# A change to a kernel

A Trainium2 kernel in raw Bass. Each change is traced through the code before it is run; then its result is given, and at the end why.

## The inputs

From the reference program:

~~~python
kernel_name = 'mk_perceiver_d1_seqx_r4_670a15'
~~~

The reference program's inputs, by name, type and shape:

~~~text
x: float32 [4, 256, 256]
ctx_1024: float32 [4, 4096, 256]
L0_xattn_w1_w: float32 [256, 256]
L0_xattn_w1_b: float32 [256]
L0_xattn_w2_w: float32 [256, 512]
L0_xattn_w2_b: float32 [256]
L0_attn_q_w: float32 [256, 256]
L0_attn_q_b: float32 [256]
L0_attn_k_w: float32 [256, 256]
L0_attn_k_b: float32 [256]
L0_attn_v_w: float32 [256, 256]
L0_attn_v_b: float32 [256]
L0_attn_o_w: float32 [256, 256]
L0_attn_o_b: float32 [256]
L0_ffn_gate_w: float32 [8, 256]
L0_ffn_wg: float32 [8, 1024, 256]
L0_ffn_wu: float32 [8, 1024, 256]
L0_ffn_wd: float32 [8, 256, 1024]
~~~

## The kernel

This version passes the check below. Parts that the changes do not touch are left out, as marked.

~~~python
import concourse.bass as bass
from concourse import mybir
from contextlib import ExitStack
# ... lines 4 to 9 stand in the diff
P = 128
BATCH, NTOK, D = 4, 256, 256
KEYS = 4096
TOK = BATCH * NTOK
TILES = TOK // P
TPB = NTOK // P
DUOS = TILES // 2
DC = D // P
KT = KEYS // P
BANK = 512
TPG = BANK // P
CHUNKS = KEYS // BANK
PIECES = KEYS // BANK
PAIR = 2
PAIRS = KT // PAIR
HEADS, DH, WIN = 16, 16, 64
HPC = P // DH
# ... lines 27 to 34 stand in the diff
NMAT = 3
MATGROUPS = MAT // BANK
SLOT_TILES = (TOK * TOPK + E * (P - 1)) // P
SLOTS = SLOT_TILES * P
ROW = D + 2
RESULTS = TOK * TOPK
WARM = 8
EPS = 1e-5
LOWEST = -3.0e38
MASKED = -1.0e30
FIRST = 1
# ... lines 46 to 49 left out
WAITING = BESIDE * CHUNKS // MATGROUPS
GPB_ACT = GPB - MATGROUPS
def perceiver(nc, x, ctx, w1_w, w1_b, w2_w, w2_b, q_w, q_b, k_w, k_b, v_w, v_b, o_w, o_b,
              gate_w, wg, wu, wd, out):
    stack = ExitStack()
    with stack:
        def sb(name, cols, dt=F32):
            return stack.enter_context(nc.sbuf_tensor(name, [P, cols], dt))
        def sem(name):
            return stack.enter_context(nc.semaphore(name))
# ... lines 60 to 62 left out
        region_a = sb("region_a", 2 * KT * D)
        region_s = sb("region_s", TPB * KEYS)
        region_w = sb("region_w", 4 * MAT)
        def cut(region, widths):
            at, parts = 0, []
            for w in widths:
                parts.append(region[:, at:at + w])
                at += w
            assert at <= region.shape[1], (at, region.shape)
            return parts
        ctx_sb = [region_a[:, n * KT * D:(n + 1) * KT * D].rearrange("p (t d) -> p t d", t=KT) for n in range(2)]
        scores = [region_s[:, n * KEYS:(n + 1) * KEYS] for n in range(TPB)]
        w_nat0, w_nat1, w_turn0, w_turn1 = cut(region_w, [MAT] * 4)
        w_nat, w_turn = [w_nat0, w_nat1], [w_turn0, w_turn1]
        xn_f, xnT_f, w1T_f, w1_nat, w2_nat, q_nat, k_nat, v_nat, o_nat = cut(
            region_s, [TILES * D, DC * TOK, DC * D, DC * D, DC * 2 * D, DC * D, DC * D, DC * D, DC * D])
# ... lines 79 to 95 stand in the diff
        rows = [r.rearrange("p (t d) -> p t d", t=TILES) for r in (rows0, rows1)]
        x3n = rows[0][:, :, 0:D]
        x3nT = x3nT_f.rearrange("p (c n) -> p c n", c=DC)
        hid = [x3nT_f[:, n * INNER:(n + 1) * INNER] for n in range(2)]
        xg0, xg1, hidT0, hidT1, yt0, yt1, silu0, silu1 = cut(region_w, [ROW] * 2 + [INNER] * 2 + [D] * 2 + [INNER] * 2)
        xg, hidT, yt, silu = [xg0, xg1], [hidT0, hidT1], [yt0, yt1], [silu0, silu1]
        y_f = region_a[:, 0:2 * TILES * D]
# ... lines 103 to 105 left out
        bfT_t = sb("bfT", DC * TOK)
        bfT = bfT_t[:, :].rearrange("p (c n) -> p c n", c=DC)
        def two_parts(name, cols):
            return [stack.enter_context(nc.sbuf_tensor(f"{name}_{part}", [P, cols], F32R)) for part in ("high", "low")]
# ... lines 110 to 113 left out
        bf_hi, bf_lo = [t[:, 2 * DC * BANK:].rearrange("p (n c k) -> p n c k", n=2, c=DC) for t in wide_parts]
# ... lines 115 to 120 left out
        vwT = sb("vwT", DC * D)[:, :].rearrange("p (c n) -> p c n", c=DC)
        owT = sb("owT", DC * D)[:, :].rearrange("p (c n) -> p c n", c=DC)
        gwT = sb("gwT", DC * E)[:, :].rearrange("p (c e) -> p c e", c=DC)
        ident = sb("ident", P)
# ... lines 125 to 131 stand in the diff
        qbc = sb("qb_cols", DC)
        kbc = sb("kb_cols", DC)
        b2r = sb("b2_rows", D)
        vbr = sb("vb_rows", D)
# ... lines 136 to 141 left out
        cmax = sb("chunk_max", TPB * CHUNKS)[:, :].rearrange("p (t c) -> p t c", t=TPB)
        nmax = sb("neg_max", TPB)
        lpart = sb("piece_sums", TPB * PIECES)[:, :].rearrange("p (t c) -> p t c", t=TPB)
# ... lines 145 to 153 stand in the diff
        ties = ties_f.rearrange("p (t e f) -> p t e f", t=TILES, e=E)
        lower_i = sb("lower_i", E * E)[:, :].rearrange("p (e f) -> p e f", e=E)
        place = sb("place", TILES * E)[:, :].rearrange("p (t e) -> p t e", t=TILES)
# ... lines 157 to 169 left out
        before = sb("chosen_before", TILES * E)[:, :].rearrange("p (t e) -> p t e", t=TILES)
# ... lines 171 to 174 left out
        first = sb("first_tile", E)
# ... lines 176 to 179 left out
        psum = stack.enter_context(nc.psum_tensor("psum", [P, 8 * BANK], F32))
        bank = [psum[:, n * BANK:(n + 1) * BANK] for n in range(8)]
# ... lines 182 to 187 left out
        ctx_loaded = [[sem(f"ctx_loaded{n}_{q}") for q in range(4)] for n in range(2)]
        w_loaded = [sem(f"w_loaded{n}") for n in range(2)]
        w_stored = [sem(f"w_stored{n}") for n in range(2)]
# ... lines 191 to 197 left out
        scores_done, scores_out = sem("scores_done"), sem("scores_out")
        max_ready, exp_done = sem("max_ready"), sem("exp_done")
        probs_turned, probsT_high, probsT_ready = sem("probs_turned"), sem("probsT_high"), sem("probsT_ready")
        pv_done = sem("pv_done")
        w_turned, w_out, waiting_out = sem("w_turned"), sem("w_out"), sem("waiting_out")
        oT_ready = sem("oT_ready")
# ... lines 204 to 212 stand in the diff
        p3_done, p3_act = sem("p3_done"), sem("p3_act")
        lm_ready, gate_exp = sem("lm_ready"), sem("gate_exp_done")
        chosen_ready, counts_done, ranks_done = sem("chosen_ready"), sem("counts_done"), sem("ranks_done")
# ... lines 216 to 226 left out
        hid_turned, hidT_ready = sem("hid_turned"), sem("hidT_ready")
        y_done, y_ready = sem("y_done"), sem("y_ready")
        y_stored = [sem(f"y_stored{n}") for n in range(2)]
# ... lines 230 to 237 stand in the diff
                 (k_nat.rearrange("p (c n) -> p c n", c=DC), k_w.rearrange("(c p) n -> p c n", p=P)),
                 (v_nat.rearrange("p (c n) -> p c n", c=DC), v_w.rearrange("(c p) n -> p c n", p=P)),
                 (o_nat.rearrange("p (c n) -> p c n", c=DC), o_w.rearrange("(c p) n -> p c n", p=P))]
        biases = [(vbr[:, :], v_b.rearrange("(a n) -> a n", a=1).broadcast_to([P, D])),
                  (obr[:, :], o_b.rearrange("(a n) -> a n", a=1).broadcast_to([P, D]))]
        for c in range(DC):
            biases.append((gwT[:, c, :], gate_w[:, c * P:(c + 1) * P].rearrange("e p -> p e")))
        biases += [(cols[:, :], b.rearrange("(c p) -> p c", p=P)) for cols, b in ((qbc, q_b), (kbc, k_b))]
# ... lines 246 to 248 left out
        def _(sp):
# ... lines 250 to 253 left out
            with nc.allow_non_contiguous_dma(reason="a small column, once"):
                for (dst, src), loaded in zip(small, [w1_loaded, b1_loaded, w2_loaded, b2_loaded] + [small_loaded] * (len(small) - 4)):
                    sp.dma_start(dst, src).then_inc(loaded, 16)
            def load_ctx(b, n, quarters):
                src = ctx[bass.ds(b, 1)].rearrange("a (p t) d -> p (a t) d", p=P)
                for q in quarters:
                    t = slice(q * KT // 4, (q + 1) * KT // 4)
                    sp.dma_start(ctx_sb[n][:, t, :], src[:, t, :]).then_inc(ctx_loaded[n][q], 16)
            def load_piece(b, k):
                e = b * EPB + k // NMAT
                m = k % NMAT
                if m < 2:
                    src = (wg, wu)[m][bass.ds(e, 1)].rearrange("a (c p) n -> p (a c) n", p=P)
                    dst = w_nat[k % 2].rearrange("p (c n) -> p c n", c=IC)
                else:
                    src = wd[bass.ds(e, 1)].rearrange("a (c p) n -> p (a c) n", p=P)
                    dst = w_nat[k % 2].rearrange("p (c n) -> p c n", c=DC)
                sp.dma_start(dst, src).then_inc(w_loaded[k % 2], 16)
            def store_piece(b, k):
# ... lines 273 to 276 left out
                else:
                    sp.wait_ge(w_out, b * GPB_ACT + (k + 1 - (k > WAITING)) * MATGROUPS + FIRST)
                sp.dma_start(wt_dram[bass.ds(e, 1), :, m * MAT:(m + 1) * MAT].rearrange("a p n -> p (a n)"),
                             w_turn[k % 2]).then_inc(w_stored[k % 2], 16)
# ... lines 281 to 356 left out
        def _(pool):
            for room in rooms:
                pool.sem_inc(room, FIRST)
            nc.gpsimd.memset(zeros, 0.0).then_inc(consts, 1)
# ... lines 361 to 364 left out
            nc.gpsimd.memset(ident[:, :], 0.0).then_inc(pool_step, 1)
            nc.gpsimd.memset(mask[0][:, :], 0.0).then_inc(pool_step, 1)
            nc.gpsimd.memset(mask[1][:, :], 0.0).then_inc(pool_step, 1)
            nc.gpsimd.memset(head_rows[:, :], 1.0).then_inc(pool_step, 1)
# ... lines 369 to 380 left out
            for t in range(TPB):
                nc.gpsimd.affine_select(out=mask[t][:, :], in_=mask[t][:, :], compare_op=ALU.is_ge, fill=MASKED, base=t * P - KEY0[t],
                                        pattern=[[-1, SEEN[t]]], channel_multiplier=1).then_inc(pool_step, 1)
            nc.gpsimd.affine_select(out=head_rows[:, :], in_=head_rows[:, :], compare_op=ALU.is_ge, fill=0.0, base=0,
                                    pattern=[[-DH, HPC]], channel_multiplier=1).then_inc(pool_step, 1)
            pool.wait_ge(pool_step, 8)
            for t in range(TPB):
                nc.gpsimd.affine_select(out=mask[t][:, :], in_=mask[t][:, :], compare_op=ALU.is_ge, fill=MASKED, base=WIN - t * P + KEY0[t],
                                        pattern=[[1, SEEN[t]]], channel_multiplier=-1).then_inc(consts, 1)
# ... lines 390 to 395 stand in the diff
                    b = i * 2 + n
                    if n == 0:
                        pool.wait_ge(scores_done, i * (2 * TPB * CHUNKS) + FIRST)
                        for m in range(2):
                            nc.gpsimd.tensor_copy(bf_hi[:, m], bfT[:, :, bass.ds(i * (2 * NTOK) + m * NTOK, NTOK)]).then_inc(queries_high, 1)
                    for g in range(0, PAIRS, 2):
                        if g == 0:
                            pool.wait_ge(scores_done, b * (TPB * CHUNKS) + TPB * CHUNKS + FIRST)
                            for q in range(4):
                                pool.wait_ge(ctx_loaded[n][q], i * 16 + 16)
                        elif g >= 4:
                            pool.wait_ge(pv_done, b * PAIRS + g - 3 + FIRST)
                        if g == 0 or g >= 4:
                            nc.gpsimd.tensor_tensor(pool_pause[:, g:g + 1], zeros[:, 0:1], zeros[:, 0:1], ALU.add)
                        nc.gpsimd.tensor_copy(val_hi[:, g % 4], ctx_sb[n][:, g * PAIR:(g + 1) * PAIR, :]).then_inc(val_high[0], 1)
            pool.wait_ge(pv_done, BATCH * PAIRS + FIRST)
# ... lines 412 to 451 stand in the diff
            pool.wait_ge(rows_ready, TOPK + 2)
            pool.wait_ge(probs_written, TOPK)
            pool.wait_ge(zero_stored, 16)
            for n in range(TOPK):
                pool.wait_ge(slots_ready, n + 1)
                for t in range(TILES):
                    pool.indirect_dma_start(
                        out=xg_dram, out_offset=bass.IndirectOffsetOnAxis(ap=slot[n][:, t:t + 1], axis=0),
                        in_=rows[n][:, t, :], in_offset=None).then_inc(scattered[n], 16)
            def store_results(j, n, before):
# ... lines 462 to 466 left out
                nc.gpsimd.tensor_tensor(pool_pause[:, 0:1], zeros[:, 0:1], zeros[:, 0:1], ALU.add).then_inc(paused, 1)
# ... lines 468 to 477 left out
        def _(act):
            def deviation(k, s):
                two = slice(2 * s, 2 * s + 2)
                act.wait_ge(var_ready, k * DUOS + s + 1)
                nc.scalar.activation(sd[:, two], mv[:, two, 1], ACT.Sqrt, bias=eps_c[:, :]).then_inc(sd_ready, 1)
            def turned_norm(k, dst, banks, done, at, out):
                deviation(k, 0)
                for s in range(DUOS):
                    if s + 1 < DUOS:
                        deviation(k, s + 1)
                    act.wait_ge(done, at + s)
                    copy(dst[:, :, 2 * s * P:(2 * s + 2) * P], bank[banks[s]].rearrange("p (c n) -> p c n", c=DC)).then_inc(out, 1)
            def copy(dst, src):
                return nc.scalar.activation(dst, src, ACT.Copy)
# ... lines 492 to 500 left out
            for s in range(4):
                act.wait_ge(setup_done, 8 + s)
                kc, half = s // 2, s % 2
                nc.scalar.activation(bfT[:, kc, half * BANK:(half + 1) * BANK], bank[(2, 7, 0, 1)[s]], ACT.Identity,
                                     bias=b1c[:, kc:kc + 1], scale=float(D) ** -0.5).then_inc(setup_act, 1)
# ... lines 506 to 509 left out
            with act.Fori(0, BATCH // 2) as i:
                for n in range(2):
                    b = i * 2 + n
                    def expert_out(g):
                        k = g // MATGROUPS
                        if g % MATGROUPS == 0:
                            act.wait_ge(w_stored[k % 2], b * (16 * PPB // 2) + 16 * (k // 2) + FIRST)
                        act.wait_ge(w_turned, b * GPB + g + 1 + FIRST)
                        copy(w_turn[k % 2][:, (g % MATGROUPS) * BANK:(g % MATGROUPS + 1) * BANK], bank[4 + g % 2]).then_inc(w_out, 1)
                    def ctx_out(ch):
                        for c in range(DC):
                            act.wait_ge(ctx_turned, b * (CHUNKS * DC) + (ch * DC + c + 1))
                            if c == 0 and ch < 2:
                                act.wait_ge(pv_done, b * PAIRS + FIRST)
                            elif c == 0:
                                act.wait_ge(scores_done, b * (CHUNKS * TPB) + (ch - 1) * TPB + FIRST)
                            copy(ctxT_hi[:, ch % 2, c, :], bank[c]).then_inc(ctxT_high, 1)
                    def probs(k):
                        for t in range(TPB):
                            part = scores[t][:, k * (KEYS // PIECES):(k + 1) * (KEYS // PIECES)]
                            nc.scalar.activation(part, part, ACT.Exp, bias=nmax[:, t:t + 1],
                                                 accum_out=lpart[:, t, k:k + 1]).then_inc(exp_done, 1)
                    def values_high(g):
                        if g >= 4:
                            act.wait_ge(pv_done, b * PAIRS + g - 3 + FIRST)
                        copy(val_hi[:, g % 4], ctx_sb[n][:, g * PAIR:(g + 1) * PAIR, :]).then_inc(val_high[1], 1)
# ... lines 536 to 541 left out
                    act.wait_ge(max_ready, b * TPB + TPB)
                    act.wait_ge(x1_ready, b + FIRST)
                    probs(0)
                    values_high(1)
                    for g in range(PAIRS):
                        act.wait_ge(probs_turned, b * PAIRS + g + 1 + FIRST)
                        act.wait_ge(pv_done, b * PAIRS + max(g - 1, 0) + FIRST)
                        copy(pT_hi[:, g % 2], bank[g % 2].rearrange("p (k n) -> p k n", k=PAIR)).then_inc(probsT_high, 1)
                        if g % 2 == 0 and g // 2 + 1 < PIECES:
                            probs(g // 2 + 1)
                        elif g % 2 == 1 and g + 2 < PAIRS:
                            values_high(g + 2)
                    for g in range(BESIDE * CHUNKS + MATGROUPS, GPB):
# ... lines 555 to 582 stand in the diff
                copy(rows[1][:, t, 0:D], x3n[:, t, :]).then_inc(rows_ready, 1)
            act.wait_ge(lm_ready, 1)
            nc.scalar.activation(ex, ex, ACT.Exp).then_inc(gate_exp, 1)
            nc.scalar.activation(act_pause[:, :], zeros[:, 0:1], ACT.Silu)
            def group_of(n, g):
                return w_up[n].rearrange("p (m c n) -> p m c n", m=2, c=DC)[:, g // 2, :, g % 2 * BANK:(g % 2 + 1) * BANK]
            def high(n, g):
                copy(w_hi[:, g % 3], group_of(n, g)).then_inc(high_ready, 1)
            def tile_step(j, n, first=False, last=False):
# ... lines 592 to 595 left out
                nc.scalar.activation(silu[n][:, 0:BANK], bank[0], ACT.Silu).then_inc(silu_ready, 1)
                act.wait_ge(g_done, j * 2 + 2)
                nc.scalar.activation(silu[n][:, BANK:INNER], bank[1], ACT.Silu).then_inc(silu_ready, 1)
# ... lines 599 to 605 left out
            def tile_hidT(j, n):
                for half in range(2):
                    act.wait_ge(hid_turned, j * 2 + half + 1)
                    copy(hidT[n][:, half * BANK:(half + 1) * BANK], bank[4 + half]).then_inc(hidT_ready, 1)
# ... lines 610 to 620 left out
        def _(dve):
            step = [0]
            def then(ins):
                step[0] += 1
                ins.then_inc(dve_step, 1)
                dve.wait_ge(dve_step, step[0])
# ... lines 627 to 649 left out
            for s in range(4):
                dve.wait_ge(setup_done, 12 + s)
                part = xr[:, 2 * s:2 * s + 2, :]
# ... lines 653 to 659 left out
            with dve.Fori(0, BATCH // 2) as i:
                for n in range(2):
# ... lines 662 to 677 left out
                    for ch in range(CHUNKS):
                        if ch + 1 < CHUNKS:
                            ctx_low(ch + 1)
                        for t in range(TPB):
                            dve.wait_ge(scores_done, b * (CHUNKS * TPB) + (ch * TPB + t + 1) + FIRST)
                            nc.vector.tensor_scalar(scores[t][:, ch * BANK:(ch + 1) * BANK], bank[2 + t], 1.0, LOWEST, ALU.mult, ALU.max,
                                                    accum_out=cmax[:, t, ch:ch + 1]).then_inc(scores_out, 1)
# ... lines 685 to 687 left out
                    def waiting_piece(g):
                        if g == 0:
                            dve.wait_ge(w_stored[WAITING % 2], b * (16 * PPB // 2) + 16 * (WAITING // 2) + FIRST)
                        at = WAITING * MATGROUPS + g
                        dve.wait_ge(w_turned, b * GPB + at + 1 + FIRST)
                        nc.vector.tensor_copy(w_turn[WAITING % 2][:, g * BANK:(g + 1) * BANK], bank[4 + at % 2]).then_inc(waiting_out, 1)
                    def values_low(g):
                        dve.wait_ge(val_high[g % 2], b * (PAIRS // 2) + g // 2 + 1)
                        nc.vector.tensor_tensor(val_lo[:, g % 4], ctx_sb[n][:, g * PAIR:(g + 1) * PAIR, :], val_hi[:, g % 4].bitcast(F32),
                                                ALU.subtract).then_inc(val_ready, 1)
                    def probs_low(g):
                        dve.wait_ge(probsT_high, b * PAIRS + g + 1)
                        nc.vector.tensor_tensor(pT_lo[:, g % 2], bank[g % 2].rearrange("p (k n) -> p k n", k=PAIR), pT_hi[:, g % 2].bitcast(F32),
                                                ALU.subtract).then_inc(probsT_ready, 1)
# ... lines 702 to 712 left out
                    dve.wait_ge(exp_done, b * (TPB * PIECES) + TPB * PIECES)
                    then_b(nc.vector.tensor_reduce(lsum[:, :], lpart, axis=X_AXIS, op=ALU.add), 1)
                    then_b(nc.vector.reciprocal(linv[:, :], lsum[:, :]), 2)
                    dve.wait_ge(pv_done, b * PAIRS + PAIRS + FIRST)
# ... lines 717 to 720 left out
                    for t in range(TPB):
                        part = xr[:, bass.ds(b * TPB + t, 1), :].rearrange("p a d -> p (a d)")
                        last = nc.vector.scalar_tensor_tensor(out=part, in0=bank[6][:, t * D:(t + 1) * D], scalar=linv[:, t:t + 1], in1=part,
                                                              op0=ALU.mult, op1=ALU.add)
                    last.then_inc(x1_ready, 1)
            step[0] += BATCH * PER
            dve.wait_ge(x1_ready, BATCH + FIRST)
            dve.wait_ge(probs_turned, BATCH * PAIRS + FIRST)
            layer_norm(1, x2n, lambda s: None)
# ... lines 730 to 791 stand in the diff
                then(nc.vector.tensor_tensor(part, part, bank[s].rearrange("p (t d) -> p t d", t=2), ALU.add))
            layer_norm(2, x3n, output)
            dve.wait_ge(p3_done, 5)
            then(nc.vector.tensor_copy(lo, bank[4][:, 0:TILES * E].rearrange("p (t e) -> p t e", t=TILES)))
            def over_e(col):
                return col.rearrange("p (t a) -> p t a", a=1).broadcast_to([P, TILES, E])
            then(nc.vector.tensor_reduce(lmax[:, :], lo, axis=X_AXIS, op=ALU.max))
            nc.vector.tensor_tensor(ex, lo, over_e(lmax[:, :]), ALU.subtract).then_inc(lm_ready, 1)
            other = lo.rearrange("p t (a f) -> p t a f", a=1).broadcast_to([P, TILES, E, E])
            own = lo.rearrange("p t (e a) -> p t e a", a=1).broadcast_to([P, TILES, E, E])
            nc.vector.tensor_tensor(above, other, own, ALU.is_gt)
# ... lines 803 to 808 left out
            nc.vector.tensor_scalar(chosen, place, float(TOPK) - 0.5, None, ALU.is_lt).then_inc(chosen_ready, 1)
# ... lines 810 to 814 left out
            nc.vector.tensor_reduce(csum[:, :], chosen.rearrange("p t e -> p e t"), axis=X_AXIS, op=ALU.add).then_inc(sums_ready, 1)
# ... lines 816 to 825 left out
            for n in range(TOPK):
                nc.vector.tensor_tensor(rows[n][:, :, D], psel[n][:, :], ginv[:, :], ALU.mult).then_inc(probs_written, 1)
# ... lines 828 to 856 left out
            def tile_hid(j, n):
                for half in range(2):
                    dve.wait_ge(silu_ready, j * 2 + half + 1)
                    dve.wait_ge(u_done, j * 2 + half + 1)
                    cols = slice(half * BANK, (half + 1) * BANK)
# ... lines 862 to 899 left out
        def _(pe):
# ... lines 901 to 924 left out
            for s in range(4):
                kc, half = s // 2, s % 2
# ... lines 927 to 944 left out
            with pe.Fori(0, BATCH // 2) as i:
                for n in range(2):
# ... lines 947 to 969 left out
                    def turn_expert(g):
# ... lines 971 to 977 left out
                        for q in range(TPG):
                            if k % NMAT < 2:
                                src = w_nat[k % 2].rearrange("p (c n) -> p c n", c=IC)[:, TPG * (gq % 2) + q, (gq // 2) * P:(gq // 2 + 1) * P]
                            else:
                                ic = 2 * gq + q // 2
                                src = w_nat[k % 2].rearrange("p (c n) -> p c n", c=DC)[:, q % 2, ic * P:(ic + 1) * P]
# ... lines 984 to 994 left out
                    def turn_probs(g):
# ... lines 996 to 1001 left out
                        for k in range(PAIR):
                            for t in range(TPB):
                                at = k * NTOK + t * P
                                last = turn(bank[g % 2][:, at:at + P], scores[t][:, (g * PAIR + k) * P:(g * PAIR + k + 1) * P])
                        last.then_inc(probs_turned, 1)
                    def weigh(g):
                        pe.wait_ge(val_ready, b * PAIRS + g + 1)
                        pe.wait_ge(probsT_ready, b * PAIRS + g + 1 + FIRST)
                        if g == 0:
                            pe.wait_ge(x1_ready, b + FIRST)
# ... lines 1012 to 1017 left out
                        last.then_inc(pv_done, 1)
# ... lines 1019 to 1031 left out
            pe.wait_ge(x1_ready, BATCH + FIRST)
            pe.wait_ge(w_out, BATCH * GPB_ACT + FIRST)
            def project(s):
                half, w, hc = s // (2 * DC), (qwT, kwT)[s // DC % 2], s % DC
                if s >= 4:
                    pe.wait_ge(p2_act, s - 3)
                for c in range(DC):
                    last = nc.tensor.matmul(bank[(4 + s) % 8], w[:, c, hc * P:(hc + 1) * P], x2nT[:, c, half * BANK:(half + 1) * BANK],
                                            start=c == 0, stop=c == DC - 1)
                last.then_inc(proj_done, 1)
            for s in range(DUOS):
                turn_two(1, s, x2n, bank[s]).then_inc(p2_done, 1)
                if s >= 1:
                    pe.wait_ge(p2_act, 2)
                    project(s - 1)
            pe.wait_ge(p2_act, 4)
# ... lines 1048 to 1109 stand in the diff
                        last = nc.tensor.matmul(bank[s][:, t * D:(t + 1) * D], headsT[:, c, (2 * s + t) * P:(2 * s + t + 1) * P],
                                                owT[:, c, :], start=c == 0, stop=c == DC - 1)
                last.then_inc(p2c_done, 1)
# ... lines 1113 to 1138 left out
            def turn_hid(j, n):
# ... lines 1140 to 1142 left out
                for half in range(2):
                    for k in range(TPG):
                        at = (half * TPG + k) * P
                        last = turn(bank[4 + half][:, k * P:(k + 1) * P], hid[n][:, at:at + P])
                    last.then_inc(hid_turned, 1)
            def tile_up(j, n):
                for g in range(2 * DC):
# ... lines 1150 to 1156 left out
                    for c in range(DC):
                        cols = slice(c * P, (c + 1) * P)
# ... lines 1159 to 1165 left out
            def tile_down(j, n, arrived):
# ... lines 1167 to 1169 left out
                for ic in range(IC):
                    if ic % TPG == 0:
                        pe.wait_ge(hidT_ready, j * 2 + ic // TPG + 1)
                    at = ic * D
# ... lines 1174 to 1212 left out
~~~

## The check

Each version is built for the chip and then run in the instruction-level simulator with its race detector on. The run must end, and the outputs must be finite and agree with the reference within bounds. A version can fail by a data race, a semaphore race, a deadlock, NaN or inf, wrong values, a read of memory that it has not written, or a refusal by the build. The simulator fills memory that was never written with NaN and refuses most reads of bytes that still belong to an earlier tile.

## Change 1, to the kernel above

~~~diff
--- before.py
+++ after.py
@@ -4,6 +4,7 @@
 F32 = mybir.dt.float32
 F32R = mybir.dt.float32r
 I32 = mybir.dt.int32
+BF16 = mybir.dt.bfloat16
 ALU = mybir.AluOpType
 ACT = mybir.ActivationFunctionType
 X_AXIS = mybir.AxisListType.X
@@ -27,8 +28,13 @@
 SEEN = [P, P + WIN]
 KEY0 = [0, P - WIN]
 UNITS = [(t, hc) for t in range(2) for hc in range(DC)]
-GROUPS = [HPC * (t + 1) // 4 for t, _ in UNITS]
-GROUP0 = [sum(GROUPS[:u]) for u in range(len(UNITS))]
+QUAD = 32
+QUADS = P // QUAD
+SIDES = 2
+GROUPS = [SIDES * (t + 1) for t, _ in UNITS]
+WORK = [(b, u) for b in range(BATCH) for u in range(len(UNITS))]
+LOOK = 3
+GROUP0 = [sum(GROUPS[v] for _, v in WORK[:n]) for n in range(len(WORK) + 1)]
 E, INNER, TOPK = 8, 1024, 2
 IC = INNER // P
 MAT = D * INNER // P
@@ -79,17 +85,16 @@
         xn = xn_f.rearrange("p (t d) -> p t d", t=TILES)
         xnT = xnT_f.rearrange("p (c n) -> p c n", c=DC)
         w1T = w1T_f.rearrange("p (c n) -> p c n", c=DC)
-        qT_f, kT_f, v_f, x2nT_f, sl0, sl1, sl2, sl3 = cut(region_a, [DC * TOK] * 4 + [HPC * P] * 2 + [HPC * NTOK] * 2)
-        qT, kT, x2nT = [r.rearrange("p (c n) -> p c n", c=DC) for r in (qT_f, kT_f, x2nT_f)]
-        v_tok = v_f.rearrange("p (t d) -> p t d", t=TILES)
+        qT_f, k_side_f, x2nT_f, sl0, sl1, sl2, sl3 = cut(region_a, [DC * TOK, SIDES * DC * TOK, DC * TOK] + [HPC * P] * 2 + [HPC * NTOK] * 2)
+        qT, x2nT = [r.rearrange("p (c n) -> p c n", c=DC) for r in (qT_f, x2nT_f)]
+        k_side = k_side_f.rearrange("p (a c n) -> p a c n", a=SIDES, c=DC)
         local = [s.rearrange("p (h k) -> p h k", h=HPC) for s in (sl0, sl1, sl2, sl3)]
         x2n_f, pT_f, _, headsT_f = cut(region_s, [TILES * D, 4 * BANK, DC * TOK, DC * TOK])
         pT = pT_f.rearrange("p (r k n) -> p r k n", r=4, k=TPG)
         x2n = x2n_f.rearrange("p (t d) -> p t d", t=TILES)
-        q_own0, q_own1, v_own_f = cut(region_w, [HPC * P, HPC * P, TPB * DC * HPC * (P + DH)])
+        v_wide_f, = cut(region_w, [TILES * HEADS * QUAD])
+        v_wide = v_wide_f.rearrange("p (t h n) -> p t h n", t=TILES, h=HEADS)
         headsT = headsT_f.rearrange("p (c n) -> p c n", c=DC)
-        q_own = [s.rearrange("p (h n) -> p h n", h=HPC) for s in (q_own0, q_own1)]
-        v_own = v_own_f.rearrange("p (t c n) -> p t c n", t=TPB, c=DC)
         w_up = [region_a[:, n * 2 * MAT:(n + 1) * 2 * MAT] for n in range(2)]
         w_down = [region_a[:, (4 + n) * MAT:(5 + n) * MAT] for n in range(2)]
         rows0, rows1, x3nT_f = cut(region_s, [TILES * ROW] * 2 + [DC * TOK])
@@ -125,7 +130,10 @@
         no_row = sb("no_row", ROW)
         zeros = no_row[:, 0:D + 1]
         mask = [sb(f"mask{t}", SEEN[t]) for t in range(TPB)]
+        ident_b = sb("ident_bf16", P, BF16)
+        mask_b = [sb(f"mask{t}_bf16", SIDES * SEEN[t], BF16) for t in range(TPB)]
         head_rows = sb("head_rows", HPC)
+        side = sb("side_rows", SIDES)
         earlier = sb("earlier", P)
         ones = sb("ones", P)
         b1c = sb("b1_cols", DC)
@@ -145,9 +153,10 @@
         lsum = sb("sums", TPB)
         linv = sb("inv_sums", TPB)
         oT = sb("cross_outT", DC * NTOK)[:, :].rearrange("p (c n) -> p c n", c=DC)
-        hmax, hbias, hsum, hinv = [sb(name, len(UNITS) * HPC)[:, :].rearrange("p (u h) -> p u h", u=len(UNITS))
-                                   for name in ("head_max", "head_bias", "head_sum", "head_inv")]
-        pause, act_pause, pool_pause = sb("pause", 1), sb("act_pause", 1), sb("pool_pause", PAIRS)
+        hmax, hsum, hinv = [sb(name, len(UNITS) * HPC)[:, :].rearrange("p (u h) -> p u h", u=len(UNITS))
+                            for name in ("head_max", "head_sum", "head_inv")]
+        pause, kb_even = sb("pause", 1), sb("kb_even", DC)
+        act_pause, pool_pause = sb("act_pause", 1), sb("pool_pause", PAIRS)
         lo = sb("logits", TILES * E)[:, :].rearrange("p (t e) -> p t e", t=TILES)
         above_f, ties_f, cmp23_f = cut(region_w[:, 4 * MAT - 2048:4 * MAT], [TILES * E * E] * 2 + [SLOT_TILES * (E - 1)])
         above = above_f.rearrange("p (t e f) -> p t e f", t=TILES, e=E)
@@ -204,9 +213,9 @@
         fused_done, x1_ready = sem("fused_done"), sem("x1_ready")
         p2_done, proj_done, p2_act, p2_dve = sem("p2_done"), sem("proj_done"), sem("p2_act"), sem("p2_dve")
         zeroed = sem("zeroed")
-        q_ready, v_ready = sem("q_ready"), sem("v_ready")
-        local_done, row_max, bias_ready, local_exp = sem("local_done"), sem("row_max"), sem("bias_ready"), sem("local_exp")
-        inv_ready, normed = sem("inv_ready"), sem("normed")
+        masks_ready, sides_ready, k_odd = sem("masks_ready"), sem("sides_ready"), sem("k_odd")
+        local_done, row_max, less_max, local_exp = sem("local_done"), sem("row_max"), sem("less_max"), sem("local_exp")
+        row_sum, inv_ready, normed = sem("row_sum"), sem("inv_ready"), sem("normed")
         local_turned, localT_ready, localpv_done = sem("local_turned"), sem("localT_ready"), sem("localpv_done")
         heads_ready = sem("heads_ready")
         p2c_done = sem("p2c_done")
@@ -230,8 +239,18 @@
         y_loaded = [sem(f"y_loaded{n}") for n in range(TILES)]
         paused = sem("paused")
         out_ready, out_stored = sem("out_ready"), sem("out_stored")
-        rooms = [w_turned, pv_done, scores_done, local_done, localpv_done, probs_turned, *w_stored, local_turned,
-                 probsT_ready, scores_out, w_out, x1_ready, row_max, localT_ready, heads_ready]
+        rooms = [w_turned, pv_done, scores_done, probs_turned, *w_stored, probsT_ready, scores_out, w_out, x1_ready]
+        def seen_scores(u):
+            t = UNITS[u][0]
+            return psum[:, 0:QUADS * BANK].rearrange("p (j n) -> p j n", j=QUADS)[:, :, 0:SIDES * SEEN[t]].rearrange(
+                "p j (a k) -> p j a k", a=SIDES)
+        def seen_local(u):
+            t = UNITS[u][0]
+            return local[u][:, :, KEY0[t]:KEY0[t] + SEEN[t]]
+        def by_quad(part):
+            return part.rearrange("p (j a) k -> p j a k", a=SIDES)
+        def over_keys(cols, u):
+            return cols.rearrange("p (h a) -> p h a", a=1).broadcast_to([P, HPC, SEEN[UNITS[u][0]]])
         small = [(w1_nat.rearrange("p (c n) -> p c n", c=DC), w1_w.rearrange("(c p) n -> p c n", p=P)),
                  (w2_nat.rearrange("p (c n) -> p c n", c=DC), w2_w.rearrange("(c p) n -> p c n", p=P)),
                  (q_nat.rearrange("p (c n) -> p c n", c=DC), q_w.rearrange("(c p) n -> p c n", p=P)),
@@ -390,6 +409,10 @@
             nc.gpsimd.affine_select(out=head_rows[:, :], in_=head_rows[:, :], compare_op=ALU.is_ge, fill=0.0, base=DH - 1,
                                     pattern=[[DH, HPC]], channel_multiplier=-1).then_inc(consts, 1)
             pool.wait_ge(consts, N_CONST)
+            nc.gpsimd.tensor_copy(ident_b[:, :], ident[:, :]).then_inc(masks_ready, 1)
+            for t in range(TPB):
+                nc.gpsimd.tensor_copy(mask_b[t][:, :].rearrange("p (a k) -> p a k", a=SIDES),
+                                      mask[t][:, :].rearrange("p (a k) -> p a k", a=1).broadcast_to([P, SIDES, SEEN[t]])).then_inc(masks_ready, 1)
             pool.wait_ge(setup_act, 11)
             with pool.Fori(0, BATCH // 2) as i:
                 for n in range(2):
@@ -412,40 +435,15 @@
             pool.wait_ge(w_turned, BATCH * GPB + FIRST)
             for n in range(2):
                 pool.wait_ge(w_stored[n], 16 * E * NMAT // 2 + FIRST)
-            nc.gpsimd.memset(v_own_f, 0.0).then_inc(zeroed, 1)
+            nc.gpsimd.memset(v_wide_f, 0.0).then_inc(zeroed, 1)
             for hc in range(DC):
                 nc.gpsimd.memset(local[DC + hc][:, :, 0:KEY0[1]], 0.0).then_inc(zeroed, 1)
             pool.dma_start(xg_dram.rearrange("(t p) d -> p t d", p=P),
                            no_row[:, :].rearrange("p (a d) -> p a d", a=1).broadcast_to([P, SLOT_TILES, ROW])).then_inc(zero_stored, 16)
-            pool.wait_ge(p2_act, 4 + DC)
-            def local_queries(b, u):
-                t, hc = UNITS[u]
-                src = qT[:, hc, bass.ds(b * NTOK + t * P, P)].rearrange("p (a n) -> p a n", a=1).broadcast_to([P, HPC, P])
-                own = head_rows[:, :].rearrange("p (h a) -> p h a", a=1).broadcast_to([P, HPC, P])
-                nc.gpsimd.tensor_tensor(q_own[u % 2], src, own, ALU.mult).then_inc(q_ready, 1)
-            def local_norm(b, u):
-                t = UNITS[u][0]
-                pool.wait_ge(inv_ready, b * len(UNITS) + u + 1)
-                part = local[u][:, :, KEY0[t]:KEY0[t] + SEEN[t]]
-                nc.gpsimd.tensor_tensor(part, part, hinv[:, u, :].rearrange("p (h a) -> p h a", a=1).broadcast_to([P, HPC, SEEN[t]]),
-                                        ALU.mult).then_inc(normed, 1)
-            def local_batch(b, more):
-                for u in range(len(UNITS)):
-                    if u < 3 or more:
-                        local_norm(b if u < 3 else b + 1, (u + 1) % 4)
-                    if u < 1 or more:
-                        pool.wait_ge(local_done, b * len(UNITS) + u + 2 + FIRST)
-                        local_queries(b if u < 1 else b + 1, (u + 3) % 4)
-            local_queries(0, 0)
-            local_queries(0, 1)
-            local_norm(0, 0)
-            pool.wait_ge(local_done, 1 + FIRST)
-            local_queries(0, 2)
-            pool.wait_ge(p2_act, 4 + 3 * DC)
-            with pool.Fori(0, BATCH - 1) as b:
-                local_batch(b, True)
-            local_batch(BATCH - 1, False)
-            pool.wait_ge(localpv_done, BATCH * len(UNITS) + FIRST)
+            for n, (b, u) in enumerate(WORK):
+                pool.wait_ge(inv_ready, n + 1)
+                nc.gpsimd.tensor_tensor(seen_local(u), seen_local(u), over_keys(hinv[:, u, :], u), ALU.mult).then_inc(normed, 1)
+            pool.wait_ge(localpv_done, len(WORK))
             for n in range(TOPK):
                 nc.gpsimd.iota(rows[n][:, :, D + 1], pattern=[[P * TOPK, TILES]], base=n, channel_multiplier=TOPK,
                                allow_small_or_imprecise_dtypes=True).then_inc(rows_ready, 1)
@@ -555,28 +553,38 @@
                         expert_out(g)
             turned_norm(1, x2nT, range(DUOS), p2_done, 1, p2_act)
             act.wait_ge(biases_loaded, 16 * len(biases))
+            act.wait_ge(sides_ready, 1 + DC)
             for s in range(4 * DC):
                 act.wait_ge(proj_done, s + 1)
-                half, (dst, bias), c = s // (2 * DC), ((qT, qbc), (kT, kbc))[s // DC % 2], s % DC
-                nc.scalar.activation(dst[:, c, half * BANK:(half + 1) * BANK], bank[(4 + s) % 8], ACT.Identity,
-                                     bias=bias[:, c:c + 1]).then_inc(p2_act, 1)
-            def local_softmax(b, u):
-                t = UNITS[u][0]
-                act.wait_ge(bias_ready, b * len(UNITS) + u + 1)
-                for h in range(HPC):
-                    part = local[u][:, h, KEY0[t]:KEY0[t] + SEEN[t]]
-                    last = nc.scalar.activation(part, part, ACT.Exp, bias=hbias[:, u, h:h + 1], scale=float(DH) ** -0.5,
-                                                accum_out=hsum[:, u, h:h + 1])
-                last.then_inc(local_exp, 1)
-            def local_batch(b, more):
-                for u in range(len(UNITS)):
-                    if u < 2 or more:
-                        local_softmax(b if u < 2 else b + 1, (u + 2) % 4)
-            local_softmax(0, 0)
-            local_softmax(0, 1)
-            with act.Fori(0, BATCH - 1) as b:
-                local_batch(b, True)
-            local_batch(BATCH - 1, False)
+                half, c = s // (2 * DC), s % DC
+                cols = slice(half * BANK, (half + 1) * BANK)
+                if s // DC % 2 == 0:
+                    nc.scalar.activation(qT[:, c, cols], bank[(4 + s) % 8], ACT.Identity, bias=qbc[:, c:c + 1]).then_inc(p2_act, 1)
+                else:
+                    nc.scalar.activation(k_side[:, 0, c, cols], bank[(4 + s) % 8], ACT.Identity, bias=kb_even[:, c:c + 1],
+                                         scale=side[:, 0:1]).then_inc(p2_act, 1)
+            def local_softmax(n):
+                b, u = WORK[n]
+                act.wait_ge(less_max, n + 1)
+                nc.scalar.activation(seen_local(u), seen_local(u), ACT.Exp, scale=float(DH) ** -0.5).then_inc(local_exp, 1)
+            def local_evict(n):
+                b, u = WORK[n]
+                for g in range(GROUPS[u]):
+                    at = GROUP0[n] + g
+                    act.wait_ge(local_turned, at + 1)
+                    copy(pT[:, at % 4], bank[4 + at % 2].rearrange("p (k n) -> p k n", k=TPG)).then_inc(localT_ready, 1)
+            def local_out(n):
+                b, u = WORK[n]
+                t, hc = UNITS[u]
+                act.wait_ge(localpv_done, n + 1)
+                copy(headsT[:, hc, b * NTOK + t * P:b * NTOK + (t + 1) * P], bank[6 + n % 2][:, 0:P]).then_inc(heads_ready, 1)
+            for n in range(LOOK):
+                local_softmax(n)
+            for n in range(len(WORK)):
+                local_evict(n)
+                local_out(n)
+                if n + LOOK < len(WORK):
+                    local_softmax(n + LOOK)
             turned_norm(2, x3nT, range(DUOS), p3_done, 1, p3_act)
             for half in range(2):
                 t = slice(half * TPG, (half + 1) * TPG)
@@ -730,62 +738,54 @@
             dve.wait_ge(xn_ready, 2 * TILES)
             dve.wait_ge(biases_loaded, 16 * len(biases))
             then(nc.vector.tensor_tensor(xr, xr, obr[:, :].rearrange("p (a d) -> p a d", a=1).broadcast_to([P, TILES, D]), ALU.add))
-            def local_values(b):
-                dve.wait_ge(localpv_done, b * len(UNITS) + FIRST)
-                for t in range(TPB):
-                    dst = v_own[:, t].rearrange("p c (h n) -> p (c h) n", h=HPC)[:, :, 0:DH]
-                    last = nc.vector.tensor_copy(dst, v_tok[:, bass.ds(b * TPB + t, 1), :].rearrange("p a (h n) -> p (a h) n", n=DH))
-                last.then_inc(v_ready, 1)
-            def local_max(b, u):
-                t = UNITS[u][0]
-                dve.wait_ge(local_done, b * len(UNITS) + u + 1 + FIRST)
-                wide = P if t == 0 else NTOK
-                nc.vector.memset(pause[:, 0:1], 0.0)
-                for h in range(HPC):
-                    at = (u * HPC * P if t == 0 else 0) + h * wide
-                    last = nc.vector.tensor_tensor_reduce(
-                        out=local[u][:, h, KEY0[t]:KEY0[t] + SEEN[t]], in0=psum[:, at:at + SEEN[t]], in1=mask[t][:, :],
-                        scale=1.0, scalar=LOWEST, op0=ALU.add, op1=ALU.max, accum_out=hmax[:, u, h:h + 1])
-                last.then_inc(row_max, 1)
-                dve.wait_ge(row_max, b * len(UNITS) + u + 1 + FIRST)
-                nc.vector.tensor_scalar(hbias[:, u, :], hmax[:, u, :], -float(DH) ** -0.5, None, ALU.mult).then_inc(bias_ready, 1)
-            def local_inv(b, u):
-                dve.wait_ge(local_exp, b * len(UNITS) + u + 1)
+            then(nc.vector.tensor_reduce(side[:, :], head_rows[:, :].rearrange("p (j a) -> p a j", a=SIDES), axis=X_AXIS, op=ALU.add))
+            nc.vector.tensor_copy(pause[:, :], zeros[:, 0:1]).then_inc(sides_ready, 1)
+            for c in range(DC):
+                nc.vector.tensor_tensor(kb_even[:, c:c + 1], kbc[:, c:c + 1], side[:, 0:1], ALU.mult).then_inc(sides_ready, 1)
+            def odd_keys(s):
+                half, c = s // (2 * DC), s % DC
+                dve.wait_ge(p2_act, 4 + s + 1)
+                nc.vector.tensor_scalar(k_side[:, 1, c, half * BANK:(half + 1) * BANK], bank[(4 + s) % 8], kbc[:, c:c + 1], side[:, 1:2],
+                                        ALU.add, ALU.mult).then_inc(k_odd, 1)
+            for s in (2, 3, 6, 7):
+                odd_keys(s)
+            def local_max(n):
+                b, u = WORK[n]
+                dve.wait_ge(local_done, n + 1)
+                nc.vector.tensor_reduce(hmax[:, u, :], seen_scores(u), axis=X_AXIS, op=ALU.max).then_inc(row_max, 1)
+                if n >= len(UNITS):
+                    dve.wait_ge(local_turned, GROUP0[n - len(UNITS) + 1])
+                dve.wait_ge(row_max, n + 1)
+                nc.vector.tensor_tensor(by_quad(seen_local(u)), seen_scores(u), by_quad(over_keys(hmax[:, u, :], u)),
+                                        ALU.subtract).then_inc(less_max, 1)
+            def local_sum(n):
+                b, u = WORK[n]
+                dve.wait_ge(local_exp, n + 1)
+                nc.vector.tensor_reduce(hsum[:, u, :], seen_local(u), axis=X_AXIS, op=ALU.add).then_inc(row_sum, 1)
+                dve.wait_ge(row_sum, n + 1)
                 nc.vector.reciprocal(hinv[:, u, :], hsum[:, u, :]).then_inc(inv_ready, 1)
-            def local_evict(b, u, groups):
-                for g in groups:
-                    at = GROUP0[u] + g
-                    dve.wait_ge(local_turned, b * sum(GROUPS) + at + 1 + FIRST)
-                    nc.vector.tensor_copy(pT[:, at % 4], bank[4 + at % 2].rearrange("p (k n) -> p k n", k=TPG)).then_inc(localT_ready, 1)
-            def local_out(b, u):
-                t, hc = UNITS[u]
-                dve.wait_ge(localpv_done, b * len(UNITS) + u + 1 + FIRST)
-                nc.vector.tensor_copy(headsT[:, hc, bass.ds(b * NTOK + t * P, P)], bank[6 + u % 2][:, 0:P]).then_inc(heads_ready, 1)
-            def local_batch(b, more):
-                for u in range(len(UNITS)):
-                    local_evict(b, u, range(2))
-                    if u < 3 or more:
-                        local_inv(b if u < 3 else b + 1, (u + 1) % 4)
-                    if u < 2 or more:
-                        local_max(b if u < 2 else b + 1, (u + 2) % 4)
-                    local_evict(b, u, range(2, GROUPS[u]))
-                    local_out(b, u)
-                if more:
-                    local_values(b + 1)
-            local_max(0, 0)
-            local_max(0, 1)
-            local_inv(0, 0)
-            for s in range(4):
+            def values(s):
                 dve.wait_ge(proj_done, 4 * DC + s + 1)
-                nc.vector.tensor_tensor(v_tok[:, 2 * s:2 * s + 2, :], bank[(4 + 4 * DC + s) % 8].rearrange("p (t d) -> p t d", t=2),
-                                        vbr[:, :].rearrange("p (a d) -> p a d", a=1).broadcast_to([P, 2, D]),
-                                        ALU.add).then_inc(p2_dve, 1)
-            dve.wait_ge(p2_dve, 4)
+                src = bank[(4 + 4 * DC + s) % 8].rearrange("p (t h d) -> p t h d", t=2, d=DH)
+                add = vbr[:, :].rearrange("p (a h d) -> p a h d", a=1, d=DH).broadcast_to([P, 2, HEADS, DH])
+                for a in range(SIDES):
+                    last = nc.vector.tensor_tensor(v_wide[:, 2 * s:2 * s + 2, a::SIDES, a * DH:(a + 1) * DH],
+                                                   src[:, :, a::SIDES, :], add[:, :, a::SIDES, :], ALU.add)
+                last.then_inc(p2_dve, 1)
             dve.wait_ge(zeroed, 1 + DC)
-            local_values(0)
-            with dve.Fori(0, BATCH - 1) as b:
-                local_batch(b, True)
-            local_batch(BATCH - 1, False)
+            local_max(0)
+            values(0)
+            values(1)
+            local_max(1)
+            local_sum(0)
+            values(2)
+            values(3)
+            local_max(2)
+            for n in range(len(WORK)):
+                if n + 1 < len(WORK):
+                    local_sum(n + 1)
+                if n + LOOK < len(WORK):
+                    local_max(n + LOOK)
             def output(s):
                 dve.wait_ge(p2c_done, s + 1)
                 part = xr[:, 2 * s:2 * s + 2, :]
@@ -1048,62 +1048,74 @@
             for s in range(DUOS - 1, 4 * DC):
                 project(s)
             pe.wait_ge(p2_act, 4 + 4 * DC)
-            def local_score(b, u):
+            def local_score(n):
+                b, u = WORK[n]
                 t, hc = UNITS[u]
-                pe.wait_ge(q_ready, b * len(UNITS) + u + 1)
-                pe.wait_ge(row_max, b * len(UNITS) + (0 if u == 1 else u) + FIRST)
-                for h in range(HPC):
-                    at = u * HPC * P + h * P if t == 0 else h * NTOK
-                    last = nc.tensor.matmul(psum[:, at:at + SEEN[t]], q_own[u % 2][:, h, :],
-                                            kT[:, hc, bass.ds(b * NTOK + KEY0[t], SEEN[t])], start=True, stop=True)
+                if n > 0:
+                    pe.wait_ge(less_max, n)
+                wide = SIDES * SEEN[t]
+                for j in range(QUADS):
+                    nc.tensor.matmul(bank[j][:, 0:wide], ident_b[:, :], mask_b[t][:, :], start=True, stop=False)
+                first = b * NTOK + KEY0[t]
+                for j in range(QUADS):
+                    quad = slice(j * QUAD, (j + 1) * QUAD)
+                    last = nc.tensor.matmul(bank[j][:, 0:wide], qT[quad, hc, b * NTOK + t * P:b * NTOK + (t + 1) * P],
+                                            k_side[quad, :, hc, first:first + SEEN[t]], start=False, stop=True)
                 last.then_inc(local_done, 1)
-            def local_turn(b, u, g):
-                tiles = UNITS[u][0] + 1
-                at = GROUP0[u] + g
-                pe.wait_ge(localT_ready, b * sum(GROUPS) + max(at - 1, 0) + FIRST)
-                for k in range(TPG):
-                    h, kt = (g * TPG + k) // tiles, k % tiles
+            def blocks(u, g):
+                kt, a = g // SIDES, g % SIDES
+                return [(k, SIDES * k + a, kt) for k in range(TPG)]
+            def local_turn(n, g):
+                b, u = WORK[n]
+                at = GROUP0[n] + g
+                if at > 1:
+                    pe.wait_ge(localT_ready, at - 1)
+                for k, h, kt in blocks(u, g):
                     last = turn(bank[4 + at % 2][:, k * P:(k + 1) * P], local[u][:, h, kt * P:(kt + 1) * P])
                 last.then_inc(local_turned, 1)
-            def local_weigh(b, u):
+            def local_weigh(n):
+                b, u = WORK[n]
                 t, hc = UNITS[u]
-                tiles = t + 1
-                if u == 0:
-                    pe.wait_ge(v_ready, b + 1)
-                pe.wait_ge(heads_ready, b * len(UNITS) + max(u - 1, 0) + FIRST)
+                if n > 1:
+                    pe.wait_ge(heads_ready, n - 1)
                 for g in range(GROUPS[u]):
-                    pe.wait_ge(localT_ready, b * sum(GROUPS) + GROUP0[u] + g + 1 + FIRST)
-                    for k in range(TPG):
-                        h, kt = (g * TPG + k) // tiles, k % tiles
-                        last = nc.tensor.matmul(bank[6 + u % 2][:, 0:P], v_own[:, kt, hc, h * P:(h + 1) * P], pT[:, (GROUP0[u] + g) % 4, k, :],
-                                                start=g == 0 and k == 0, stop=g == GROUPS[u] - 1 and k == TPG - 1)
+                    at = GROUP0[n] + g
+                    pe.wait_ge(localT_ready, at + 1)
+                    for k, h, kt in blocks(u, g):
+                        last = nc.tensor.matmul(bank[6 + n % 2][k * QUAD:(k + 1) * QUAD, 0:P], v_wide[:, b * TPB + kt, hc * HPC + h, :],
+                                                pT[:, at % 4, k, :], start=g == 0, stop=g == GROUPS[u] - 1)
                     if g + 2 < GROUPS[u]:
-                        local_turn(b, u, g + 2)
+                        local_turn(n, g + 2)
                 last.then_inc(localpv_done, 1)
-            def local_batch(b, more):
-                for u in range(len(UNITS)):
-                    pe.wait_ge(normed, b * len(UNITS) + u + 1)
-                    local_turn(b, u, 0)
-                    local_turn(b, u, 1)
-                    if u < 2 or more:
-                        local_score(b if u < 2 else b + 1, (u + 2) % 4)
-                    local_weigh(b, u)
-            local_score(0, 0)
-            local_score(0, 1)
-            for s in range(4):
+            def value_rows(s):
                 at = 4 + 4 * DC + s
                 pe.wait_ge(p2_act, at - 7)
+                if s >= 2:
+                    pe.wait_ge(k_odd, s - 1)
                 for t in range(2):
                     for c in range(DC):
                         last = nc.tensor.matmul(bank[at % 8][:, t * D:(t + 1) * D], x2nT[:, c, (2 * s + t) * P:(2 * s + t + 1) * P],
                                                 vwT[:, c, :], start=c == 0, stop=c == DC - 1)
                 last.then_inc(proj_done, 1)
+            pe.wait_ge(k_odd, 4)
+            pe.wait_ge(masks_ready, 1 + TPB)
+            local_score(0)
+            value_rows(0)
+            value_rows(1)
+            local_score(1)
+            value_rows(2)
+            value_rows(3)
+            local_score(2)
             pe.wait_ge(p2_dve, 4)
             pe.wait_ge(zeroed, 1 + DC)
-            with pe.Fori(0, BATCH - 1) as b:
-                local_batch(b, True)
-            local_batch(BATCH - 1, False)
-            pe.wait_ge(heads_ready, BATCH * len(UNITS) + FIRST)
+            for n in range(len(WORK)):
+                pe.wait_ge(normed, n + 1)
+                local_turn(n, 0)
+                local_turn(n, 1)
+                if n + LOOK < len(WORK):
+                    local_score(n + LOOK)
+                local_weigh(n)
+            pe.wait_ge(heads_ready, len(WORK))
             for s in range(4):
                 for t in range(2):
                     for c in range(DC):
~~~

### Trace

1. Hunks in order.
 - Constants: BF16, QUAD=32, QUADS=4, SIDES=2, GROUPS=[2,2,4,4], WORK of 16 (b,u) pairs, LOOK=3, a global GROUP0.
 - Regions: `kT` and `v_tok` become `k_side` in region_a; `v_own` and `q_own` become `v_wide` in region_w.
 - New SBUF: `ident_b`, `mask_b`, `side`, `kb_even`; `hbias` is dropped.
 - Semaphores: masks_ready, sides_ready, k_odd, less_max, row_sum are added; six names leave `rooms`.
 - Pool: bf16 copies, the `v_wide` memset, an unrolled normalization.
 - ACT: the key eviction, one Exp per unit, the evictions of pT and heads.
 - DVE: sides, odd keys, max, subtract, sum, values.
 - PE: row-tiled scores in banks 0-3, transposes in banks 4-5, column-tiled weighing in banks 6-7.

2. Region sizes. region_a holds 2*32*256 = 16384 columns; the cut is 2048+4096+2048+1024+1024+2048+2048 = 14336. x2nT still starts at 6144 and the local buffers at 8192. region_w holds 8192 and `v_wide` takes 8*16*32 = 4096. New SBUF is 256+1280+8+8 bytes less 128 for `hbias`, under 1.5 KiB; the total cannot be formed from the printed lines.

3. Semaphores without FIRST. Each printed wait on local_done, localpv_done, local_turned, row_max, localT_ready and heads_ready now counts from 0 (`n + 1`, `at + 1`, `len(WORK)`). Does a printed line still add FIRST to one of them? None does. The sync engine's lines 281-356 are left out.

4. Sides and keys. head_rows[p,h] is 1 for 16h <= p <= 16h+15, so `side[:,0]` is 1 on even heads' rows and `side[:,1]` on odd ones. `then` waits for `side` before kb_even is formed; sides_ready reaches 1+2 = 3, which ACT awaits. ACT gives side*proj + kb*side; DVE gives (proj+kb)*side. Both equal the masked key. A per-partition scale with a bias on ACT, and two fp32 pointer scalars on DVE, are legal forms.

5. Do ACT and DVE meet in one key bank? Banks for s=2,3,6,7 are 6,7,2,3. DVE waits for p2_act 4+s+1, so ACT's read of that bank has ended. PE waits for p2_act 12 and k_odd 4 before `local_score(0)` touches banks 0-3. `value_rows` writes banks 4-7 after the same k_odd 4. Closed.

6. Scores. The mask matmul has K=128 in bf16, start=True, width 256 or 384, inside one bank. The quad matmul j has K=32 from partition 32j, start=False, same bank. Ident times mask gives 0 or about -1e30 and sets the bits, so q·k adds. Could different row tiles share a bank? Quad j writes only bank j, so the PSUM warning about different row tiles is not met. The mask matmul uses the whole array before it, and the Trainium skill's TensorE page says matmuls complete in program order. masks_ready 3 covers both bf16 operands. Side 0 of quad j selects head 2j and side 1 head 2j+1; `seen_scores` is [j,a,k], so h=2j+a matches `by_quad`. The reduce output is [P,8] against [P,4,2]: equal counts; no printed line shows a refusal.

7. Softmax. DVE reads PSUM as in0 and SBUF hmax as in1, so there is one PSUM input. row_max n+1 is awaited before hmax is read. The Exp has scale 0.25 on score minus max; masked keys give 0 and each row sees itself, so the sum is at least 1 and the reciprocal is finite. PE's `less_max, n` protects banks 0-3 for n=1 (1), n=8 (8), n=15 (15).

8. Reuse of `local[u]`. For n=4 DVE waits for local_turned 2 = GROUP0[1], all turns of work 0; for n=15, GROUP0[12] = 36, the end of work 11. Pool's write preceded those turns through `normed`. hinv reuse is ordered by the same chain.

9. Transposes and pT. Turn `at` uses bank 4+at%2 and waits for localT_ready at-1, so at-2 is evicted: at=2 waits 1, at=47 waits 46. ACT writes pT[at%4] with only local_turned at+1: is the read of at-4 finished? Group g+2 is turned after group g is weighed, and groups 0 and 1 of a unit after all of the previous unit is weighed. Hence at-4 is read before that increment.

10. Weighing. For k, output partitions 32k..32k+31 take heads 2k and 2k+1. `v_wide` fills columns 0:16 for even heads and 16:32 for odd, the rest zeroed. Their sum lands at partition 32k+16a+d, the heads' layout. start at g=0 clears only the written quadrant in bank × quadrant terms on the PSUM page, so four column tiles do not disturb each other. Bank 6+n%2 waits heads_ready n-1, that is work n-2 evicted. The memset reaches PE and DVE through zeroed 3.

11. Left-hand padding. For t=1 columns 0:64 are zeroed by Pool and read by turns with kt=0; seen columns 64:256 are written by DVE. PE waits for zeroed 3. No byte is read unwritten.

12. Deadlock by hand. PE: score0, values 0,1, score1 (less_max 1), values 2,3, score2 (less_max 2). DVE: max0, values 0,1, max1, sum0 (exp 1), values 2,3, max2. ACT softmax 0..2 follow less_max 1..3. Loop n=0: sum1; PE has normed 1, turns 0 and 1, score3 (less_max 3), then weigh0 fed by ACT's evict0. DVE max3 follows score3. n=1: DVE sum2, max4 needs local_turned 2 and local_done 5; PE score4 needs less_max 4, given by max3. ACT softmax3 needs less_max 4, also before. At n=12, LOOK gives score 15; n=13..15 have none on any engine. PE's order keeps score(n+3) ahead of weigh(n), so ACT's wait in `local_out` does not block it. No cycle.

13. After the stage. Pool's iota overlays pT only after localpv_done 16; ACT's x3nT overlays headsT after PE's projections; PE reuses banks 0-3 after heads_ready 16, which follows DVE's last less_max through normed.

14. Weighing. No printed line yields a fault. The riskiest new access is ACT's pT write without its own room count, closed by turn g+2 being issued after weigh g. Remaining doubt lies in builder checks on shapes and small tiles, and in left-out waits. The forecast is a pass.

Verdict before the run: it passes the check (chance of passing: 77 in 100).

### Result

The version passed the check. It also gave the right result on a Trainium2 chip.

## Why change 1 passed

A near version failed with a data race:

~~~text
PsumBankConflict: PSUM bank conflict (core 0): Activation READ(psum) and the earlier DVE READ(psum) both use PSUM bank 6, partitions 0-31, and nothing orders them: the earlier instruction is DVE instruction #378 and engine Activation is only synchronized with DVE instructions through #377.
[cut]
~~~

From that version to this one:

~~~diff
--- before.py
+++ after.py
@@ -745,5 +745,5 @@
             def odd_keys(s):
                 half, c = s // (2 * DC), s % DC
-                dve.wait_ge(proj_done, s + 1)
+                dve.wait_ge(p2_act, 4 + s + 1)
                 nc.vector.tensor_scalar(k_side[:, 1, c, half * BANK:(half + 1) * BANK], bank[(4 + s) % 8], kbc[:, c:c + 1], side[:, 1:2],
                                         ALU.add, ALU.mult).then_inc(k_odd, 1)
~~~

Each key projection bank is now read by two engines. ACT evicts it with `nc.scalar.activation(k_side[:, 0, c, cols], bank[(4 + s) % 8], ...)` after `proj_done, s + 1`, and DVE reads the same bank in `odd_keys(s)`. The line that keeps this right is `dve.wait_ge(p2_act, 4 + s + 1)`: p2_act stands at 4 after `turned_norm(1, ...)`, so for s=2 DVE waits for 7, the increment of ACT's own read of bank 6. For s=3, 6 and 7 the waits are 8, 11 and 12, on banks 7, 2 and 3.

The near version waited only for `proj_done, s + 1`, the condition ACT also waits for, so both engines were released together. Its message names an Activation read and an earlier DVE read on bank 6, which is (4+2)%8. DVE #378 is likely `odd_keys(2)`: ACT is synchronized through #377, likely the last `sides_ready` increment.

The deciding rule is on the PSUM skill page and agrees with the message: two engines may not access one bank × quadrant at once, reads against reads included. PE's `pe.wait_ge(k_odd, 4)` then keeps later writes off these banks until DVE has read them.

The trace in hindsight. The forecast was right. Step 5 decided it: it asked whether ACT and DVE meet in a key bank, and its banks 6, 7, 2 and 3 and the wait `4+s+1` recount correctly. Step 14 ranked the pT write as riskiest; its closure holds, but the near run points at step 5's bank. Steps 2 and 3 touched left-out lines (the full space total, lines 281-356), and step 6 left the [P,8] against [P,4,2] shapes to the builder. The result settles these: the build accepted the shapes and space, and no left-out wait broke the run. The chip run also gave the right result.

To carry over. When a change makes a second engine read a PSUM bank that another engine evicts, check that one waits for the other's completed read; a shared wait on the producing matmul does not order the two reads.
